# A change to a kernel

A Trainium2 kernel in Tile for eight cores. Each change is traced through the code before it is run; then its result is given, and at the end why.

## The reference

~~~python
import numpy as np
import jax
import jax.numpy as jnp
def _softmax(x, axis=-1):
    return jax.nn.softmax(x, axis=axis)
def _gelu(x):
    return jax.nn.gelu(x, approximate=True)
def _silu(x):
    return jax.nn.silu(x)
def _sigmoid(x):
    return jax.nn.sigmoid(x)
def _layernorm(x, axis=-1, eps=1e-05):
    m = jnp.mean(x, axis=axis, keepdims=True)
    v = jnp.var(x, axis=axis, keepdims=True)
    return (x - m) / jnp.sqrt(v + eps)
def _scatter_add(tgt, idx, src, axis=0):
    return tgt.at[idx].add(src)
def _segment_sum(src, seg, n):
    return jax.ops.segment_sum(src, seg, n)
kernel_name = 'mk_rec_standalone_d1_rec_r8_3a3ae0'
def setup_float32(seed: int=0):
    np.random.seed(seed)
    _w = jnp.asarray
    def _rec_inputs():
        import jax
        import jax.numpy as jnp
        _rk = jax.random.key(0)
        r_x0 = -9.80646e-05 + 1.00041 * jax.random.normal(jax.random.fold_in(_rk, 1), (2048, 128), jnp.float32)
        r_x = 0.00222621 + 0.99962 * jax.random.normal(jax.random.fold_in(_rk, 2), (2048, 128), jnp.float32)
        return (r_x0, r_x)
    r_x0, r_x = _rec_inputs()
    def _L0_rec_setup():
        import jax, jax.numpy as jnp
        import numpy as np
        B, FIELD, H_PREV, H_NEXT = (512, 128, 128, 256)
        key = jax.random.key(0)
        k0, k1, k2, k3 = jax.random.split(key, 4)
        x0 = jax.random.normal(k0, (B, FIELD), dtype=jnp.float32)
        x = jax.random.normal(k1, (B, H_PREV), dtype=jnp.float32)
        fan_in = H_PREV * FIELD
        bound = 1.0 / np.sqrt(fan_in)
        W = jax.random.uniform(k2, (H_NEXT, FIELD, H_PREV), dtype=jnp.float32, minval=-bound, maxval=bound)
        b = jax.random.uniform(k3, (H_NEXT,), dtype=jnp.float32, minval=-bound, maxval=bound)
        return {'x0': x0, 'x': x, 'W': W, 'b': b}
    _L0_rec_all = _L0_rec_setup()
    _L0_rec_in = {k: v for k, v in _L0_rec_all.items() if k in ('W', 'b')}
    del _L0_rec_all
    return {'r_x0': r_x0, 'r_x': r_x, 'L0_rec_W': _L0_rec_in['W'], 'L0_rec_b': _L0_rec_in['b']}
def reference_float32(r_x0, r_x, L0_rec_W, L0_rec_b):
    import jax
    import jax.numpy as jnp
    def _L0_rec_ref(x0, x, W, b):
        import jax, jax.numpy as jnp
        import numpy as np
        B, FIELD, H_PREV, H_NEXT = (512, 128, 128, 256)
        outer = x0[:, :, None] * x[:, None, :]
        out = jnp.einsum('bfp,ofp->bo', outer, W) + b
        return out[:, :, None]
    y = _L0_rec_ref(r_x0, r_x, L0_rec_W, L0_rec_b)
    return y
_drawn_inputs = setup_float32
def setup_float32(seed=0):
    import zlib
    import numpy as np
    out = dict(_drawn_inputs(seed))
    spreads = {}
    factors = {'L0_rec_b': 7.738}
    for name, (base, spread) in spreads.items():
        noise = np.random.default_rng([zlib.crc32(name.encode()), seed]).standard_normal(out[name].shape)
        drawn = base * np.exp(spread * noise) if base else spread * noise
        out[name] = jnp.asarray(drawn.astype(out[name].dtype))
    for name, factor in factors.items():
        out[name] = (out[name] * factor).astype(out[name].dtype)
    return out
def setup_inputs():
    return {k: jnp.asarray(v).astype(jnp.bfloat16) for k, v in setup_float32(0).items()}
def reference(**inputs):
    out = reference_float32(**{k: v.astype(jnp.float32) for k, v in inputs.items()})
    return jax.tree.map(lambda v: v.astype(jnp.bfloat16), out)
~~~

## The kernel

This version passes the check below.

~~~python
from concourse import mybir
from concourse.libnrt import (
    PhysicalAddress,
    get_dma_mask_from_physical,
    logical_to_physical_core_id,
)
B, F, P, O = 2048, 128, 128, 256
N = 8
BL = B // N
T = BL // 128
EARLY = 16
GRP = 8
SPREADS = [(16, 4), (20, 4)] + [(f, 8) for f in range(24, 128, 8)]
LOADS = [4, 4, 8, 8, 8, 8, 8, 10, 10, 12, 12, 12, 12, 12]
ACCS = [(0, 0, 256), (1, 0, 192), (1, 192, 64)]
BF = mybir.dt.bfloat16
F32 = mybir.dt.float32
E = mybir.EngineType
MUL = mybir.AluOpType.mult
def input_shard_spec():
    rows = (("core_a", "core_b", "hbm"), None)
    return {"r_x0": rows, "r_x": rows}
def steps():
    arrive = []
    t = 1600.0
    for n in LOADS:
        t += max(1180.0, 224.0 * n + 280.0)
        arrive += [t + 700.0] * n
    for f in range(EARLY):
        arrive[f] = max(arrive[f], 3600.0 + 240.0 * f)
    t = 7800.0
    for f, n in SPREADS:
        t += 360.0 + 127.0 * n
        for h in range(f, f + n):
            arrive[h] = max(arrive[h], t + 1000.0)
    order, now, done = [], 3700.0, [0] * len(ACCS)
    while min(done) < F:
        rate = 1.2 if now < 5000.0 else 2.4 if now < 8400.0 else 1.95
        for a, (_, _, cols) in enumerate(ACCS):
            if done[a] < F and arrive[done[a]] <= now:
                order.append((a, done[a]))
                done[a] += 1
                now += cols / rate
                break
        else:
            now += 50.0
    return order
def kernel(tc, ins, outs):
    nc = tc.nc
    x0_d, x_d, w_d, b_d = (
        ins["r_x0"],
        ins["r_x"],
        ins["L0_rec_W"],
        ins["L0_rec_b"],
    )
    out_d = outs[0]
    w_rows = w_d.rearrange("o f p -> o (f p)")
    with (
        tc.sbuf_pool(name="const", bufs=1) as const,
        tc.sbuf_pool(name="wide", bufs=1) as wide,
        tc.sbuf_pool(name="bcp", bufs=3) as bcp,
        tc.psum_pool(name="acc", bufs=1) as accp,
        tc.psum_pool(name="tp", bufs=1) as tpp,
        tc.psum_pool(name="pb", bufs=4) as pbp,
        tc.manual_schedule(engines={E.PE, E.DVE, E.Activation, E.Pool, E.SP}),
    ):
        ident = const.tile([128, 128], BF, name="ident")
        zero = const.tile([128, 512], BF, name="zero")
        xs = const.tile([128, T, P], BF, name="xs")
        x0s = const.tile([128, T, F], BF, name="x0s")
        xT = const.tile([P, BL], BF, name="xT")
        x0T = const.tile([F, BL], BF, name="x0T")
        x0flat = const.tile([128, 32, BL], BF, name="x0flat")
        bias = const.tile([128, O], BF, name="bias")
        dummy = const.tile([128, 2], BF, name="dummy")
        wt, w_of = [], []
        for c, n in enumerate(LOADS):
            wt.append(wide.tile([P, n, O], BF, name=f"w{c}"))
            w_of += [wt[c][:, i, :] for i in range(n)]
        outer = [
            wide.tile([P, GRP, BL], BF, name=f"outer{g}") for g in range(F // GRP)
        ]
        y = [const.tile([128, O], BF, name=f"y{t}") for t in range(T)]
        every = [const.tile([128, N, O], BF, name=f"every{t}") for t in range(T)]
        acc = [
            accp.tile([128, cols], F32, name=f"acc{a}")
            for a, (_, _, cols) in enumerate(ACCS)
        ]
        nc.sync.dma_start(out=xs[:], in_=x_d.rearrange("(q t) p -> q t p", t=T))
        nc.sync.dma_start(out=x0s[:], in_=x0_d.rearrange("(q t) f -> q t f", t=T))
        f = 0
        for c, n in enumerate(LOADS):
            nc.sync.dma_start_transpose(
                out=wt[c][:], in_=w_rows[:, f * P : (f + n) * P]
            )
            f += n
        nc.vector.memset(zero[:], 0.0)
        nc.gpsimd.memset(ident[:], 0.0)
        nc.gpsimd.affine_select(
            out=ident[:],
            in_=ident[:],
            compare_op=mybir.AluOpType.not_equal,
            fill=1.0,
            base=0,
            pattern=[[-1, 128]],
            channel_multiplier=1,
        )
        nc.gpsimd.partition_broadcast(dummy[:], ident[0:1, 0:2])
        tr = tpp.tile([128, 2, BL], BF, name="tr")
        def warm(n, cols):
            spare = pbp.tile([128, 512], F32, name="pb")
            for _ in range(n):
                nc.tensor.matmul(
                    spare[:, 0:cols], zero[:, 0:128], zero[:, 0:cols],
                    start=True, stop=True,
                )
        def spread(f):
            pb = pbp.tile([128, 2, BL], F32, name="pb")
            for i in range(2):
                for t in range(T):
                    nc.tensor.matmul(
                        pb[:, i, t * 128 : (t + 1) * 128],
                        x0s[:, t, f + i : f + i + 1].to_broadcast([128, 128]),
                        ident[:],
                        start=True,
                        stop=True,
                    )
            g, k = divmod(f, GRP)
            src = pb
            if (f // 2) % 2:
                src = bcp.tile([128, 2, BL], BF, name="pbs")
                nc.scalar.copy(src[:], pb[:])
            for h, n in ([(0, 1), (1, 1)] if f == 0 else [(0, 2)]):
                nc.vector.tensor_tensor(
                    outer[g][:, k + h : k + h + n, :],
                    src[:, h : h + n, :],
                    xT[:].unsqueeze(1).to_broadcast([128, n, BL]),
                    MUL,
                )
        def flatten(g):
            nc.gpsimd.dma_start(
                out=x0flat[32 * g : 32 * g + 1, :, :], in_=x0T[32 * g : 32 * g + 32, :]
            )
        warm(7, 256)
        for t in range(T):
            cols = slice(t * 128, (t + 1) * 128)
            nc.tensor.transpose(tr[:, 0, cols], xs[:, t, :], ident[:])
        nc.vector.tensor_copy(xT[:], tr[:, 0, :])
        for f in range(0, 4, 2):
            spread(f)
        for t in range(T):
            cols = slice(t * 128, (t + 1) * 128)
            nc.tensor.transpose(tr[:, 1, cols], x0s[:, t, :], ident[:])
        nc.scalar.copy(x0T[:], tr[:, 1, :])
        flatten(0)
        nc.scalar.dma_start(out=bias[:], in_=b_d[:].partition_broadcast(128))
        for f in range(4, 8, 2):
            spread(f)
        order = steps()
        for n, (a, f) in enumerate(order):
            t, o, cols = ACCS[a]
            if n in (2, 4, 6, 8):
                spread(8 + n - 2)
            if n == 8:
                for h, w in SPREADS:
                    g, m = divmod(h, 32)
                    q, k = divmod(h, GRP)
                    bc = bcp.tile([128, w, BL], BF, name="bc")
                    nc.gpsimd.partition_broadcast(
                        bc[:], x0flat[32 * g : 32 * g + 1, m : m + w, :]
                    )
                    if h == 64:
                        nc.gpsimd.remote_dma_hostgen_rebase()
                    if h in (16, 20, 24):
                        flatten(1 + (h - 16) // 4)
                    nc.vector.tensor_tensor(
                        outer[q][:, k : k + w, :],
                        bc[:],
                        xT[:].unsqueeze(1).to_broadcast([128, w, BL]),
                        MUL,
                    )
            nc.tensor.matmul(
                acc[a][:],
                outer[f // GRP][:, f % GRP, t * 128 : (t + 1) * 128],
                w_of[f][:, o : o + cols],
                start=f == 0,
                stop=f == F - 1,
            )
            if f == F - 1:
                nc.vector.tensor_tensor(
                    y[t][:, o : o + cols],
                    acc[a][:],
                    bias[:, o : o + cols],
                    mybir.AluOpType.add,
                )
        rows = out_d.rearrange("(r q t) o u -> t q r (o u)", r=N, t=T)
        with tc.collective(
            replica_groups=[list(range(N))],
            shared_outs=[e[:] for e in every],
            sems=len(ACCS),
        ) as cc:
            for arm in tc.SwitchCoreId([E.Pool, E.SP]):
                me = arm.logical % N
                base = arm.logical - me
                phys = [
                    logical_to_physical_core_id(base + r, arm.node_id_4)
                    for r in range(N)
                ]
                masks = [get_dma_mask_from_physical(p, phys[0]) for p in phys]
                arrivals = sum(bin(m).count("1") for m in masks[1:])
                root = PhysicalAddress.from_phys(phys[0], node_id=arm.node_id_4)
                if not me:
                    cc.wait_entry_barrier(synchronizes=[e[:] for e in every])
                for a, (t, o, cols) in enumerate(ACCS):
                    if me:
                        cc.remote_dma(
                            every[t][:, me, o : o + cols],
                            y[t][:, o : o + cols],
                            remote_sem=cc.sems[a],
                            pid=root.pnc,
                            routing_id=root.rid,
                            dma_engine_mask=masks[me],
                        )
                    else:
                        cc.wait_inc(cc.sems[a], arrivals, acquire=[every[t][:]])
                        if o + cols == O:
                            nc.sync.dma_start(out=rows[t, :, 0, :], in_=y[t][:])
                            nc.sync.dma_start(
                                out=rows[t, :, 1:, :], in_=every[t][:, 1:, :]
                            )
~~~

## The check

Each version is built for the chip and then run in the instruction-level simulator with its race detector on. The run must end, and the outputs must be finite and agree with the reference within bounds. A version can fail by a data race, a semaphore race, a deadlock, NaN or inf, wrong values, a read of memory that it has not written, or a refusal by the build. The simulator fills memory that was never written with NaN and refuses most reads of bytes that still belong to an earlier tile. Tile gives a tile its slot at its first write; tiles of one tag take their slots in the order in which the code first writes them, while other ready work may be reordered; a deadlock over slots is found when the kernel is built.

## Change 1, to the kernel above

~~~diff
--- before.py
+++ after.py
@@ -10,8 +10,8 @@
 T = BL // 128
 EARLY = 16
 GRP = 8
-SPREADS = [(16, 4), (20, 4)] + [(f, 8) for f in range(24, 128, 8)]
-LOADS = [4, 4, 8, 8, 8, 8, 8, 10, 10, 12, 12, 12, 12, 12]
+SPREADS = [(f, 8) for f in range(16, 128, 8)]
+LOADS = [8, 8, 8, 8, 10, 10, 12, 12, 12, 12, 14, 14]
 ACCS = [(0, 0, 256), (1, 0, 192), (1, 192, 64)]
 BF = mybir.dt.bfloat16
 F32 = mybir.dt.float32
@@ -22,20 +22,20 @@
     return {"r_x0": rows, "r_x": rows}
 def steps():
     arrive = []
-    t = 1600.0
+    t = 2010.0
     for n in LOADS:
-        t += max(1180.0, 224.0 * n + 280.0)
-        arrive += [t + 700.0] * n
+        arrive += [t + 224.0 * n + 900.0] * n
+        t += max(1176.0, 224.0 * n + 280.0)
     for f in range(EARLY):
-        arrive[f] = max(arrive[f], 3600.0 + 240.0 * f)
-    t = 7800.0
+        arrive[f] = max(arrive[f], 4000.0 + 250.0 * f)
+    t = 5400.0
     for f, n in SPREADS:
-        t += 360.0 + 127.0 * n
+        t += 375.0 + 125.0 * n
         for h in range(f, f + n):
-            arrive[h] = max(arrive[h], t + 1000.0)
-    order, now, done = [], 3700.0, [0] * len(ACCS)
+            arrive[h] = max(arrive[h], t + 1300.0)
+    order, now, done = [], 4000.0, [0] * len(ACCS)
     while min(done) < F:
-        rate = 1.2 if now < 5000.0 else 2.4 if now < 8400.0 else 1.95
+        rate = 1.2 if now < 4979.0 else 2.4 if now < 8393.0 else 1.95
         for a, (_, _, cols) in enumerate(ACCS):
             if done[a] < F and arrive[done[a]] <= now:
                 order.append((a, done[a]))
@@ -43,7 +43,7 @@
                 now += cols / rate
                 break
         else:
-            now += 50.0
+            now += 20.0
     return order
 def kernel(tc, ins, outs):
     nc = tc.nc
@@ -137,25 +137,21 @@
                     xT[:].unsqueeze(1).to_broadcast([128, n, BL]),
                     MUL,
                 )
-        def flatten(g):
-            nc.gpsimd.dma_start(
-                out=x0flat[32 * g : 32 * g + 1, :, :], in_=x0T[32 * g : 32 * g + 32, :]
-            )
         warm(7, 256)
         for t in range(T):
             cols = slice(t * 128, (t + 1) * 128)
             nc.tensor.transpose(tr[:, 0, cols], xs[:, t, :], ident[:])
         nc.vector.tensor_copy(xT[:], tr[:, 0, :])
-        for f in range(0, 4, 2):
-            spread(f)
         for t in range(T):
             cols = slice(t * 128, (t + 1) * 128)
             nc.tensor.transpose(tr[:, 1, cols], x0s[:, t, :], ident[:])
         nc.scalar.copy(x0T[:], tr[:, 1, :])
-        flatten(0)
+        nc.scalar.dma_start(
+            out=x0flat[0:128:32, :, :], in_=x0T[:].rearrange("(g m) b -> g m b", g=4)
+        )
+        for f in range(0, 8, 2):
+            spread(f)
         nc.scalar.dma_start(out=bias[:], in_=b_d[:].partition_broadcast(128))
-        for f in range(4, 8, 2):
-            spread(f)
         order = steps()
         for n, (a, f) in enumerate(order):
             t, o, cols = ACCS[a]
@@ -171,8 +167,6 @@
                     )
                     if h == 64:
                         nc.gpsimd.remote_dma_hostgen_rebase()
-                    if h in (16, 20, 24):
-                        flatten(1 + (h - 16) // 4)
                     nc.vector.tensor_tensor(
                         outer[q][:, k : k + w, :],
                         bc[:],
@@ -223,8 +217,10 @@
                         )
                     else:
                         cc.wait_inc(cc.sems[a], arrivals, acquire=[every[t][:]])
-                        if o + cols == O:
-                            nc.sync.dma_start(out=rows[t, :, 0, :], in_=y[t][:])
-                            nc.sync.dma_start(
-                                out=rows[t, :, 1:, :], in_=every[t][:, 1:, :]
-                            )
+                        nc.sync.dma_start(
+                            out=rows[t, :, 0, o : o + cols], in_=y[t][:, o : o + cols]
+                        )
+                        nc.sync.dma_start(
+                            out=rows[t, :, 1:, o : o + cols],
+                            in_=every[t][:, 1:, o : o + cols],
+                        )
~~~

### Trace

1. The hunks, in order.
 - `SPREADS` and `LOADS` change. This alters the shapes of the `w{c}` tiles and of the `bc` broadcasts.
 - The constants in `steps()` change. This alters only the order of the accumulating matmuls.
 - `flatten` and its four Pool DMAs go. One Activation DMA now fills `x0flat[0:128:32]` from a rearranged `x0T`.
 - The `x0s` transposes into `tr[:, 1]` now precede all `spread` calls, and the bias DMA follows `spread(6)`.
 - The root's output DMAs are issued per accumulator rather than once per `t`.

2. Shapes of `LOADS`: four 8s are 32, two 10s make 52, four 12s make 100, and two 14s make 128. `w_of` therefore has 128 entries, and the last transpose ends at column 128*128. The tiles still total 128*512 = 65,536 bytes per partition, so space does not grow.

3. Shapes of `SPREADS`: h = 16, 24, ..., 120, always w = 8.
 - At h=16, `divmod(16, 8)` gives q=2, k=0, and `m`=16 selects 16:24.
 - At h=64, g=2 and m=0, and the rebase is still reached.
 - At h=120, g=3 and m=24 select 24:32, and q=15.
 - `bc` stays at most 8*256*2 = 4096 bytes with three slots. Every outer row from 16 to 127 is written exactly once, while `spread` covers 0 to 15.

4. Does the new order read `outer` before it is written?
 - `arrive[0:8]` starts from 2010+1792+900 = 4702, and the early term raises f=3..7 to 4750, 5000, 5250, 5500 and 5750. The second load gives 4082+1792+900 = 6774 for f=8..15.
 - `now` climbs by 20 from 4000 to 4720. The first trips are (0,0) to 4933, (0,1) to 5147, (0,2) to 5253, (0,3) to 5360, (0,4) to 5467, (0,5) to 5573 and (0,6) to 5680.
 - n=7 is (1,0), reaching 5760, and n=8 is (0,7).
 - All of these have f ≤ 7, written by `spread(0)` to `spread(6)` before the loop. At n=8 `spread(14)` and every broadcast are emitted before that matmul.
 - Later trips, up to f=127, come after all writers. Each accumulator advances `done[a]` in sequence, so `start=f == 0` comes first and `stop` last.

5. Can the moved `spread` calls block? PE, DVE and Activation get their work in the same relative sequence: PE fills `pb`, Activation copies for f=2, 6, 10, 14, and DVE multiplies. Four `pb` slots are released by those consumers, none of which needs a later PE instruction. The DVE broadcast products follow `spread(14)` and need Pool, which needs `x0flat`, which needs Activation's copy of `tr[:, 1]`, already emitted. No cycle appears.

6. `tr` is [128, 2, 256] bf16, 1024 bytes, so both halves share one bank. The second pair of transposes now directly follows DVE's read `nc.vector.tensor_copy(xT[:], tr[:, 0, :])`. That is a PE write beside a DVE read in one bank, which must be ordered. Tile tracks same-bank pairs of two engines within a tensor and inserts the wait, so the removed spreads were not the ordering.

7. The bias DMA still fills all of `bias` before the final adds read it, and Tile carries that dependency across engines. Moving its issue behind Activation copies only delays it.

8. The output tail: for a=0 the pieces are columns 0:256 of t=0. For a=1 and a=2 they are 0:192 and 192:256 of t=1. Each `cc.wait_inc(cc.sems[a], arrivals, ...)` uses its own semaphore, and the DMA after it reads only the columns that accumulator's senders wrote. A late write to 192:256 is disjoint from the read of 0:192. The three pieces cover the output once, `y` included. This holds.

9. The new flattening DMA is `out=x0flat[0:128:32, :, :], in_=x0T[:].rearrange("(g m) b -> g m b", g=4)`. Both sides are [4, 32, 256]. The destination is sound: dim 0 steps 32 partitions, and m and b lie within a row. Broadcasts read exactly partitions 0, 32, 64 and 96.

10. Is the source pattern legal? `x0T` has f on partitions and b along the row, 512 bytes per partition. Viewed as g, m, b, dim 0 steps 32 partitions and m, a later dim, steps one whole partition. The Trainium skill's DMA page says that an SBUF-side pattern whose non-leading dim steps whole partitions builds and runs but mis-addresses, since only dim 0 selects partitions. The shape-register exemption named there is for a destination, and this is a source.

11. Run by hand under that rule.
 - g=0, m=0 reads partition 0, bytes 0:512 of `x0T`, which is right.
 - g=0, m=1 should read partition 1, but reads 512 bytes further along partition 0, past the tile's end.
 - g=0, m=31 reads from 15,872 bytes past the tile's start.
 - Groups 1 to 3 repeat this from partitions 32, 64 and 96.

 Only 4 of the 128 intended rows are fetched. The rest come from whatever is allocated after `x0T`. The removed lines avoided this: `x0T[32 * g : 32 * g + 32, :]` kept all 32 partitions in dim 0.

12. What do those bytes hold? The printed lines do not give slot addresses. Neighbours are other `const` tiles such as `x0flat`, `bias`, `y` or `every`, several of which are unwritten this early. A read there is out of the tile's bounds and plausibly meets bytes never written. If all were finite, the products for most f ≥ 16 would be wrong instead. A builder check could refuse the pattern, and a simulator that walks flat partition indices would accept it; the lines do not settle either.

13. Weighing: order, slots, bank use, tail semaphores and shapes all hold. The one serious place is the source of the flattening DMA, reached on every schedule before the first broadcast. The forecast is an access outside `x0T`, reaching unwritten or foreign bytes, with a build refusal next. A pass remains quite possible if partition-stepping inner dims are carried as flat indices.

Verdict before the run: it reads memory that it has not written, or goes out of bounds (chance of passing: 47 in 100).

### Result

The version read memory that it had not written, or went out of bounds.

~~~text
concourse.bass_interp.WorkerFailure: Worker process crashed during simulation: 1 (exit code 1), 2 (exit code 1), 3 (exit code 1), 4 (exit code 1), 5 (exit code 1), 6 (exit code 1), 7 (exit code 1), 8 (exit code 1)
Worker 1 raised ValueError: x0T_119: access pattern [[8192, 4], [1, 8192]] at element offset 0, with 2-byte elements, spans bytes [0, 16384) of each partition, counted from the tensor's first byte there, but the tensor's bytes there are [0, 512). On trn2 a run past the end does not wrap into the next partition: it lands on whatever is allocated after the tensor in the same one. Keep the access inside the tensor, or allocate one tensor that covers the whole range
(The other workers' errors are in this exception's `raised`, and on stderr.)
~~~

## Trying a fix

Steps 10 and 11 found this fault. The message gives `x0T_119` the pattern `[[8192, 4], [1, 8192]]`: four starts of 32 * 256 elements, each run being 16384 bytes in one partition, where the tile has 512. A repair needs 32 partitions in dim 0.

~~~diff
--- before.py
+++ after.py
@@ -147,7 +147,8 @@
             nc.tensor.transpose(tr[:, 1, cols], x0s[:, t, :], ident[:])
         nc.scalar.copy(x0T[:], tr[:, 1, :])
-        nc.scalar.dma_start(
-            out=x0flat[0:128:32, :, :], in_=x0T[:].rearrange("(g m) b -> g m b", g=4)
-        )
+        for g in range(4):
+            nc.scalar.dma_start(
+                out=x0flat[32 * g : 32 * g + 1, :, :], in_=x0T[32 * g : 32 * g + 32, :]
+            )
         for f in range(0, 8, 2):
             spread(f)
~~~

Each of the four DMAs now walks 32 partitions of `x0T` in dim 0 and 512 bytes in each, and fills one row of `x0flat`, with the pattern pair the passing version used. They stay on Activation, behind the copy they read. The remaining risk is a fault hidden so far, in the per-accumulator output DMAs beside remote writes to `every[1]`, or around the rebase now that Pool issues no plain DMA. Both look sound, so a pass is likely. Chance of passing: 82 in 100.

The patched version passed the check.

The patch cures the fault: each source now reaches its rows through dim 0, and no check was loosened. The run does not prove the other hunks one by one, and the patched version was not run on a chip. It gives up only the merging into one DMA: four are issued, still from Activation. "A repair needs 32 partitions in dim 0" is too narrow: any split with every row in dim 0 qualifies.

## Why change 1 failed

The deciding rule stands on the Trainium skill's DMA page: in an SBUF-side pattern only dim 0 selects partitions, and later steps stay inside that partition's row. Before the change each `flatten(g)` sliced 32 partitions and kept them all in dim 0.

The result on a chip would be wrong too: the page reports, measured on trn2, that such a DMA runs and reads what lies after the tensor. Of the 112 rows broadcast, 109 would be wrong.

The trace in hindsight. The forecast was right, and steps 10 and 11 decided it. Step 12 guessed at the neighbours of `x0T`, since slot addresses are not printed; the refusal came from the tensor's bounds, so no neighbour mattered.

The result settles the doubts left open in steps 12 and 13: the simulator did not take the pattern as flat partition indices, and the refusal came during simulation, not from the build. The patched version keeps the other hunks that steps 2 to 8 examined, and they pass together. It does not keep the strided destination of step 9, so its pass says nothing of that destination.

To carry over. When several DMAs that each slice partitions are merged into one with a rearranged SBUF view, write each SBUF side as [step, count] pairs and check that only dim 0 crosses partitions and that the later dims fit in one partition's row; a destination walked through a DGE shape register may step partitions in later dims.
